# A change to a kernel

A Trainium2 kernel in Tile. Each change is traced through the code before it is run; then its result is given, and at the end why.

## The reference

~~~python
import numpy as np
import jax
import jax.numpy as jnp
def _softmax(x, axis=-1):
    return jax.nn.softmax(x, axis=axis)
def _gelu(x):
    return jax.nn.gelu(x, approximate=True)
def _silu(x):
    return jax.nn.silu(x)
def _sigmoid(x):
    return jax.nn.sigmoid(x)
def _layernorm(x, axis=-1, eps=1e-05):
    m = jnp.mean(x, axis=axis, keepdims=True)
    v = jnp.var(x, axis=axis, keepdims=True)
    return (x - m) / jnp.sqrt(v + eps)
def _scatter_add(tgt, idx, src, axis=0):
    return tgt.at[idx].add(src)
def _segment_sum(src, seg, n):
    return jax.ops.segment_sum(src, seg, n)
kernel_name = 'mk_prb_d1_jaxref_r4_b26716'
def setup_inputs(seed: int=0):
    np.random.seed(seed)
    _w = jnp.asarray
    def _L0_attn_setup():
        import jax, jax.numpy as jnp
        import numpy as np
        import math
        D_MODEL = 512
        NUM_HEADS = 16
        HEAD_DIM = D_MODEL // NUM_HEADS
        key = jax.random.key(seed)
        k_x, k_wqkv, k_bqkv, k_wo, k_bo = jax.random.split(key, 5)
        B, S = (2, 512)
        scale = 1.0 / math.sqrt(D_MODEL)
        return {'x': jax.random.normal(k_x, (B, S, D_MODEL), dtype=jnp.float32), 'w_qkv': jax.random.normal(k_wqkv, (3 * D_MODEL, D_MODEL), dtype=jnp.float32) * scale, 'b_qkv': jax.random.normal(k_bqkv, (3 * D_MODEL,), dtype=jnp.float32) * 0.01, 'w_out': jax.random.normal(k_wo, (D_MODEL, D_MODEL), dtype=jnp.float32) * scale, 'b_out': jax.random.normal(k_bo, (D_MODEL,), dtype=jnp.float32) * 0.01}
    _L0_attn_in = _L0_attn_setup()
    def _L0_ffn_setup():
        import jax, jax.numpy as jnp
        import numpy as np
        HIDDEN = 512
        INTER = 1408
        B, S = (2, 512)
        def _ternary(key, shape):
            return jax.random.randint(key, shape, -1, 2).astype(jnp.float32)
        key = jax.random.key(seed)
        ks = jax.random.split(key, 7)
        x = jax.random.normal(ks[0], (B, S, HIDDEN), dtype=jnp.float32)
        gate_w = _ternary(ks[1], (INTER, HIDDEN))
        up_w = _ternary(ks[2], (INTER, HIDDEN))
        down_w = _ternary(ks[3], (HIDDEN, INTER))
        gate_s = jax.random.uniform(ks[4], (INTER,), minval=0.01, maxval=0.1, dtype=jnp.float32)
        up_s = jax.random.uniform(ks[5], (INTER,), minval=0.01, maxval=0.1, dtype=jnp.float32)
        down_s = jax.random.uniform(ks[6], (HIDDEN,), minval=0.01, maxval=0.1, dtype=jnp.float32)
        return {'x': x, 'gate_w': gate_w, 'up_w': up_w, 'down_w': down_w, 'gate_s': gate_s, 'up_s': up_s, 'down_s': down_s}
    _L0_ffn_in = _L0_ffn_setup()
    _d = {'L0_attn_x': _L0_attn_in['x'], 'L0_attn_w_qkv': _L0_attn_in['w_qkv'], 'L0_attn_b_qkv': _L0_attn_in['b_qkv'], 'L0_attn_w_out': _L0_attn_in['w_out'], 'L0_attn_b_out': _L0_attn_in['b_out'], 'L0_ffn_gate_w': _L0_ffn_in['gate_w'], 'L0_ffn_up_w': _L0_ffn_in['up_w'], 'L0_ffn_down_w': _L0_ffn_in['down_w'], 'L0_ffn_gate_s': _L0_ffn_in['gate_s'], 'L0_ffn_up_s': _L0_ffn_in['up_s'], 'L0_ffn_down_s': _L0_ffn_in['down_s']}
    _x0 = _d['L0_attn_x']
    _d['L0_attn_x'] = jax.random.normal(jax.random.fold_in(jax.random.key(seed), 1), (16, 512, 512), dtype=_x0.dtype)
    del _x0
    return _d
def reference(L0_attn_x, L0_attn_w_qkv, L0_attn_b_qkv, L0_attn_w_out, L0_attn_b_out, L0_ffn_gate_w, L0_ffn_up_w, L0_ffn_down_w, L0_ffn_gate_s, L0_ffn_up_s, L0_ffn_down_s):
    def _L0_attn_ref(x, w_qkv, b_qkv, w_out, b_out):
        import jax, jax.numpy as jnp
        import numpy as np
        import math
        D_MODEL = 512
        NUM_HEADS = 16
        HEAD_DIM = D_MODEL // NUM_HEADS
        B, S, D = x.shape
        H, Hd = (NUM_HEADS, HEAD_DIM)
        qkv = jnp.einsum('bsd,ed->bse', x, w_qkv) + b_qkv
        qkv = qkv.reshape(B, S, 3, H, Hd)
        q = jnp.transpose(qkv[:, :, 0], (0, 2, 1, 3))
        k = jnp.transpose(qkv[:, :, 1], (0, 2, 1, 3))
        v = jnp.transpose(qkv[:, :, 2], (0, 2, 1, 3))
        scores = jnp.einsum('bhqd,bhkd->bhqk', q, k) / math.sqrt(Hd)
        causal = jnp.triu(jnp.full((S, S), -jnp.inf, dtype=scores.dtype), k=1)
        scores = scores + causal[None, None]
        attn = jax.nn.softmax(scores, axis=-1)
        out = jnp.einsum('bhqk,bhkd->bhqd', attn, v)
        out = jnp.transpose(out, (0, 2, 1, 3)).reshape(B, S, D)
        return jnp.einsum('bsd,ed->bse', out, w_out) + b_out
    def _L0_ffn_ref(x, gate_w, up_w, down_w, gate_s, up_s, down_s):
        import jax, jax.numpy as jnp
        import numpy as np
        HIDDEN = 512
        INTER = 1408
        B, S = (2, 512)
        def _ternary(key, shape):
            return jax.random.randint(key, shape, -1, 2).astype(jnp.float32)
        b, s, h = x.shape
        xf = x.reshape(b * s, h)
        g = jnp.einsum('th,ih->ti', xf, gate_w) * gate_s
        u = jnp.einsum('th,ih->ti', xf, up_w) * up_s
        hdn = jax.nn.silu(g) * u
        out = jnp.einsum('ti,hi->th', hdn, down_w) * down_s
        return out.reshape(b, s, -1)
    x = L0_attn_x
    xn = _layernorm(x, axis=-1)
    x = x + _L0_attn_ref(xn, L0_attn_w_qkv, L0_attn_b_qkv, L0_attn_w_out, L0_attn_b_out) + _L0_ffn_ref(xn, L0_ffn_gate_w, L0_ffn_up_w, L0_ffn_down_w, L0_ffn_gate_s, L0_ffn_up_s, L0_ffn_down_s)
    return x
_drawn_inputs = setup_inputs
def setup_inputs(seed=0):
    import zlib
    import numpy as np
    out = dict(_drawn_inputs(seed))
    spreads = {}
    factors = {'L0_attn_b_qkv': 8.0, 'L0_attn_b_out': 8.0}
    for name, (base, spread) in spreads.items():
        noise = np.random.default_rng([zlib.crc32(name.encode()), seed]).standard_normal(out[name].shape)
        drawn = base * np.exp(spread * noise) if base else spread * noise
        out[name] = jnp.asarray(drawn.astype(out[name].dtype))
    for name, factor in factors.items():
        out[name] = (out[name] * factor).astype(out[name].dtype)
    return out
~~~

## The kernel

This version passes the check below.

~~~python
import math
from contextlib import ExitStack
import concourse.bass as bass
import concourse.tile as tile
from concourse import mybir
from concourse.masks import make_identity
from concourse._compat import with_exitstack
F16 = mybir.dt.float16
F32 = mybir.dt.float32
I32 = mybir.dt.int32
AF = mybir.ActivationFunctionType
ALU = mybir.AluOpType
AX = mybir.AxisListType
PSUM = bass.MemoryType.PSUM
NB, S, D = 16, 512, 512
H, HD = 16, 32
I = 1408
P = 128
KC = D // P
IC = I // P
NT = S // P
NG = H // 4
EPS = 1e-5
KROW = 99
def newton_rsqrt(nc, y, v, t):
    yi = y.bitcast(I32)
    nc.vector.tensor_scalar(yi, v.bitcast(I32), 1, None, ALU.logical_shift_right)
    nc.vector.tensor_scalar(yi, yi, -1, 0x5F3759DF, ALU.mult, ALU.add)
    for _ in range(3):
        nc.vector.scalar_tensor_tensor(t, v, -0.5, y, ALU.mult, ALU.mult)
        nc.vector.tensor_tensor(t, t, y, ALU.mult)
        nc.vector.scalar_tensor_tensor(y, t, 1.5, y, ALU.add, ALU.mult)
@with_exitstack
def fast_path(ctx, tc, good, x, wqkvT, bqk, bv, woT, bo, wgT, wuT, wdT, gs, us, dsc, out):
    nc = tc.nc
    pool = lambda name, **kw: ctx.enter_context(tc.tile_pool(name=name, bufs=1, **kw))
    cp = pool("const")
    wk = pool("work")
    pp = pool("psum", space=PSUM)
    def tmp32(name, tag="tmp32", bufs=4):
        return wk.tile([P, 512], F32, tag=tag, name=name, bufs=bufs)
    def tmp16(name):
        return wk.tile([P, 512], F16, tag="tmp16", name=name, bufs=4)
    def mm(name, dt=F32):
        return pp.tile([P, 512], dt, tag="mm", name=name, bufs=3)
    ident = cp.tile([P, P], F32, name="ident")
    make_identity(nc, ident)
    ident16 = cp.tile([P, P], F16, name="ident16")
    nc.vector.tensor_copy(ident16, ident)
    sel = cp.tile([32, 4, P], F16, name="sel")
    sel16 = cp.tile([32, 16], F32, name="sel16")
    nc.vector.tensor_tensor(sel16, ident[0:32, 0:16], ident[0:32, 16:32], ALU.add)
    nc.vector.tensor_copy(
        sel.rearrange("p i (j d) -> p (i j) d", j=4), sel16.unsqueeze(2).to_broadcast([32, 16, 32])
    )
    mask = cp.tile([P, 512], mybir.dt.bfloat16, name="mask")
    nc.gpsimd.memset(mask, 0.0)
    nc.gpsimd.affine_select(
        mask[:, 384:512], mask[:, 384:512], [[-1, P]], ALU.is_ge, -1e30, base=0, channel_multiplier=1
    )
    bqk_c = cp.tile([P, 8], F32, name="bqk_c")
    bv_b = cp.tile([P, 512], F32, name="bv_b")
    bo_b = cp.tile([P, 512], F32, name="bo_b")
    ds_b = cp.tile([P, 512], F32, name="ds_b")
    gt_c = cp.tile([P, IC], F32, name="gt_c")
    gu_c = cp.tile([P, IC], F32, name="gu_c")
    flags = cp.tile([P, 48], F32, name="flags")
    vmin = cp.tile([P, NT], F32, name="vmin")
    nc.gpsimd.memset(vmin, 3e38)
    def absmax(col, src, axis=AX.X):
        nc.vector.tensor_reduce(flags[:, col : col + 1], src, axis, ALU.max, apply_absolute_value=True)
    def small_constants():
        nc.sync.dma_start(bqk_c, bqk)
        nc.sync.dma_start(bv_b, bv.partition_broadcast(P))
        gsus = tmp32("gsus", "r32", 1)
        gs_c, us_c = gsus[:, 0:IC], gsus[:, IC : 2 * IC]
        nc.sync.dma_start(gs_c, gs)
        nc.sync.dma_start(us_c, us)
        nc.sync.dma_start(bo_b, bo.partition_broadcast(P))
        nc.sync.dma_start(ds_b, dsc.partition_broadcast(P))
        nc.vector.tensor_scalar(bqk_c[:, 0:4], bqk_c[:, 0:4], 16.0 / math.sqrt(HD), None, ALU.mult)
        nc.vector.tensor_scalar(bqk_c[:, 4:8], bqk_c[:, 4:8], 8.0, None, ALU.mult)
        nc.vector.tensor_scalar(bv_b, bv_b, 32.0, None, ALU.mult)
        absmax(42, bqk_c[:, 0:4])
        absmax(43, bqk_c[:, 4:8])
        absmax(44, bv_b)
        absmax(45, gs_c)
        absmax(46, us_c)
        nc.vector.tensor_scalar(gt_c, gs_c, 2.0 ** -11, None, ALU.mult)
        nc.vector.scalar_tensor_tensor(gu_c, gs_c, 2.0 ** -17, us_c, ALU.mult, ALU.mult)
    NS = 2
    QSt = [cp.tile([P, 4, 512], F16, name=f"QS{n}") for n in range(NS)]
    KSt = [cp.tile([P, 4, 512], F16, name=f"KS{n}") for n in range(NS)]
    for n in range(NS):
        nc.gpsimd.memset(KSt[n][96:99], 2.0 ** -9)
        nc.gpsimd.memset(KSt[n][96:98], 4.0)
        nc.gpsimd.memset(KSt[n][96:97], 8192.0)
    wq_h = cp.tile([P, KC, 3 * D], F16, name="wq_h")
    wq_l = cp.tile([P, KC, 3 * D], F16, name="wq_l")
    wo_h = cp.tile([P, KC, D], F16, name="wo_h")
    wo_l = cp.tile([P, KC, D], F16, name="wo_l")
    wg = cp.tile([P, KC, I], F16, name="wg")
    wu = cp.tile([P, KC, I], F16, name="wu")
    wd = cp.tile([P, IC, D], F16, name="wd")
    stage_tags = (["tmp32"] * 4 + ["y"] * 4 + ["p32"] * 3 + ["xr"]) * 2
    stage_bufs = dict(tmp32=4, y=4, p32=3, xr=1)
    def load_split(src, h, l, name, tag):
        t = tmp32(name, tag, stage_bufs[tag])
        nc.sync.dma_start(t, src)
        nc.scalar.mul(h, t, 256.0)
        nc.vector.scalar_tensor_tensor(l, t, 256.0, h, ALU.mult, ALU.subtract)
    def load_wqkv(part):
        cols = slice(part * 512, part * 512 + 512)
        for kc in range(KC):
            load_split(
                wqkvT[kc * P : (kc + 1) * P, cols], wq_h[:, kc, cols], wq_l[:, kc, cols], f"wq_{part}_{kc}",
                stage_tags.pop(0),
            )
    def load_wo(kc):
        load_split(woT[kc * P : (kc + 1) * P, :], wo_h[:, kc, :], wo_l[:, kc, :], f"wo_{kc}", "y")
    def load_gu(c0):
        c1 = min(c0 + 512, I)
        for dst, src in ((wg, wgT), (wu, wuT)):
            nc.gpsimd.dma_start(dst[:, :, c0:c1], src[:, c0:c1].rearrange("(k p) f -> p k f", p=P))
    def load_wd(i0, i1):
        nc.gpsimd.dma_start(
            wd[:, i0:i1, :], wdT[i0 * P : i1 * P, :].rearrange("(k p) f -> p k f", p=P)
        )
    events = []
    def at(when, fn, *a):
        events.append((when, len(events), fn, a))
    def late(fn, *a):
        with tc.issue_after(last["rowmax"].ins):
            fn(*a)
    class Fill:
        def __init__(self):
            self.items, self.total = [], 0.0
        def pe(self, dur, fn, *a):
            self.items.append((dur, fn, a))
            self.total += dur
        def after(self, lag, fn, *a):
            self.items.append((None, fn, a, lag))
        def place(self, t0, length):
            t, k = t0, length / max(self.total, 1e-9)
            for it in self.items:
                if it[0] is None:
                    at(t + it[3], it[1], *it[2])
                else:
                    at(t, it[1], *it[2])
                    t += it[0] * k
    def mm_group(f, ps, ops, piece=4):
        n = len(ops)
        def run(k0, k1):
            for k in range(k0, k1):
                l, r = ops[k]()
                nc.tensor.matmul(ps(), l, r, start=(k == 0), stop=(k == n - 1))
        for k0 in range(0, n, piece):
            k1 = min(k0 + piece, n)
            f.pe(0.2135 * (k1 - k0), run, k0, k1)
    class Lazy:
        def __init__(self, make):
            self.make, self.t = make, None
        def __call__(self):
            if self.t is None:
                self.t = self.make()
            return self.t
    st = [dict() for _ in range(NB)]
    grp = {}
    last = {}
    def ln_load(b):
        s = st[b]
        s["xs"] = []
        for tb in range(NT):
            xc = wk.tile([P, 512], F32, tag="xc", name=f"xc_{b}_{tb}", bufs=4)
            nc.sync.dma_start(xc, x[b, tb * P : (tb + 1) * P, :])
            s["xs"].append(xc)
        s["mv"] = wk.tile([P, NT, 2], F32, tag="mv", name=f"mv_{b}", bufs=2)
        s["bs"] = wk.tile([P, NT, 6], F32, tag="bs", name=f"bs_{b}", bufs=1)
    def ln_stat(b, tb):
        s = st[b]
        nc.vector.bn_stats(s["bs"][:, tb, :], s["xs"][tb])
        nc.vector.bn_aggr(s["mv"][:, tb, :], s["bs"][:, tb, :])
    def ln_rstd(b):
        s = st[b]
        v, y, t = (wk.tile([P, NT], F32, tag="ln_" + n, name=f"ln_{n}_{b}", bufs=1) for n in "vyt")
        nc.vector.tensor_scalar(v, s["mv"][:, :, 1], EPS, 2.0 ** -20, ALU.add, ALU.mult)
        nc.vector.tensor_tensor(vmin, vmin, s["mv"][:, :, 1], ALU.min)
        newton_rsqrt(nc, y, v, t)
        s["rstd"] = y
    def ln_norm(b, tb):
        s = st[b]
        xc = s["xs"][tb]
        nc.vector.tensor_scalar(
            xc, xc, s["mv"][:, tb, 0:1], s["rstd"][:, tb : tb + 1], ALU.subtract, ALU.mult
        )
    def ln_tr(f, b, kc):
        s = st[b]
        ps = Lazy(lambda: mm(f"lnT_{b}_{kc}"))
        def tr():
            if kc == 0:
                s["xh"] = wk.tile([P, KC, 512], F16, tag="xh", name=f"xh_{b}", bufs=2)
                s["xl"] = wk.tile([P, KC, 512], F16, tag="xl", name=f"xl_{b}", bufs=2)
            for tb in range(NT):
                nc.tensor.transpose(
                    ps()[:, tb * P : (tb + 1) * P], s["xs"][tb][:, kc * P : (kc + 1) * P], ident
                )
        f.pe(0.45, tr)
        f.after(0.3, lambda: nc.scalar.copy(s["xh"][:, kc, :], ps()))
        f.after(1.0, lambda: nc.vector.tensor_tensor(s["xl"][:, kc, :], ps(), s["xh"][:, kc, :], ALU.subtract))
    def qk_proj(f, b, g, which):
        s = st[b]
        off = which * 512 + g * P
        nm = f"{b}_{g}_{which}"
        ps = Lazy(lambda: mm("qk_" + nm))
        t = Lazy(lambda: tmp32("qkt_" + nm))
        h = Lazy(lambda: tmp16("qkh_" + nm))
        l = Lazy(lambda: tmp16("qkl_" + nm))
        mm_group(
            f,
            ps,
            [
                (lambda w=w, xx=xx, kc=kc: (w[:, kc, off : off + P], s[xx][:, kc, :]))
                for w, xx in ((wq_h, "xh"), (wq_h, "xl"), (wq_l, "xh"))
                for kc in range(KC)
            ],
        )
        sc = 2.0 ** -14 / math.sqrt(HD) if which == 0 else 2.0 ** -15
        bias = bqk_c[:, 4 * which + g : 4 * which + g + 1]
        f.after(0.3, lambda: nc.scalar.activation(t(), ps(), AF.Identity, bias=bias, scale=sc))
        f.after(1.2, lambda: nc.vector.tensor_copy(h(), t()))
        f.after(1.8, lambda: nc.gpsimd.tensor_tensor(l(), t(), h(), ALU.subtract))
        s[("qk", g, which)] = (h, l)
    def qk_place(b, g):
        slot = (b * NG + g) % NS
        for which in (0, 1):
            h, l = st[b].pop(("qk", g, which))
            dst = (QSt if which == 0 else KSt)[slot]
            order = (h, h, l) if which == 0 else (h, l, h)
            for r, src in enumerate(order):
                nc.sync.dma_start(dst[32 * r : 32 * r + 32], src())
    def v_proj(f, b, tb):
        s = st[b]
        ps = Lazy(lambda: mm(f"v_{b}_{tb}"))
        t = Lazy(lambda: tmp32(f"vt_{b}_{tb}"))
        if tb == 0:
            s["vh"] = Lazy(lambda: wk.tile([P, NT, 512], F16, tag="vh", name=f"vh_{b}", bufs=2))
            s["vl"] = Lazy(lambda: wk.tile([P, NT, 512], F16, tag="vl", name=f"vl_{b}", bufs=2))
        mm_group(
            f,
            ps,
            [
                (lambda w=w, xx=xx, kc=kc: (s[xx][:, kc, tb * P : (tb + 1) * P], w[:, kc, 1024:1536]))
                for xx, w in (("xh", wq_h), ("xh", wq_l), ("xl", wq_h))
                for kc in range(KC)
            ],
        )
        def cast():
            nc.vector.scalar_tensor_tensor(t(), ps(), 2.0 ** -13, bv_b, ALU.mult, ALU.add)
            nc.vector.tensor_copy(s["vh"]()[:, tb, :], t())
        f.after(0.3, cast)
        f.after(
            1.5, lambda: nc.gpsimd.tensor_tensor(s["vl"]()[:, tb, :], t(), s["vh"]()[:, tb, :], ALU.subtract)
        )
    def s1_step(when, b, g, j, i):
        slot = (b * NG + g) % NS
        c = j * 4 + i
        n = (i + 1) * P
        ps = Lazy(lambda: pp.tile([P, 512], F32, tag="s1", name=f"s1_{b}_{g}_{j}_{i}", bufs=2))
        d = grp[(b, g)]
        def score():
            nc.tensor.matmul(
                ps()[:, :n],
                QSt[slot][0:96, j, i * P : (i + 1) * P],
                KSt[slot][0:96, j, 0:n],
                start=True,
                stop=True,
            )
        def rowmax():
            last["rowmax"] = nc.vector.tensor_tensor_reduce(
                ps()[:, :n], ps()[:, :n], mask[:, 512 - n :], -(2.0 ** -7), 3e38, ALU.add, ALU.min,
                d["negm"]()[:, c : c + 1],
            )
        def rowsum():
            nc.scalar.activation(
                ps()[:, :n], ps()[:, :n], AF.Exp, bias=d["negm"]()[:, c : c + 1], scale=-1.0,
                accum_out=d["den"]()[:, c : c + 1],
            )
        at(when, score)
        at(when + 0.35, rowmax)
        at(when + 0.55 + 0.15 + 0.001 * n, rowsum)
    def s1_fin(when, b, g):
        slot = (b * NG + g) % NS
        d = grp[(b, g)]
        nm = f"{b}_{g}"
        pc = Lazy(lambda: wk.tile([P, 80], F16, tag="pc", name="pc_" + nm, bufs=1))
        ps = Lazy(lambda: pp.tile([P, 512], F16, tag="s2", name="mT_" + nm, bufs=2))
        mT = Lazy(lambda: wk.tile([80, P], F16, tag="mT", name="mTs_" + nm, bufs=2))
        def pieces():
            p, negm, den = pc(), d["negm"](), d["den"]()
            r1 = wk.tile([P, 16], F32, tag="r1", name="r1_" + nm, bufs=1)
            r2 = wk.tile([P, 16], F32, tag="r2", name="r2_" + nm, bufs=1)
            rd = wk.tile([P, 16], F32, tag="rd", name="rd_" + nm, bufs=1)
            nc.vector.tensor_scalar(p[:, 32:48], negm, 2.0 ** -6, None, ALU.mult)
            nc.vector.scalar_tensor_tensor(r1, p[:, 32:48], -64.0, negm, ALU.mult, ALU.add)
            nc.vector.tensor_scalar(p[:, 48:64], r1, 32.0, None, ALU.mult)
            nc.vector.scalar_tensor_tensor(r2, p[:, 48:64], -(2.0 ** -5), r1, ALU.mult, ALU.add)
            nc.vector.tensor_scalar(p[:, 64:80], r2, 2.0 ** 16, None, ALU.mult)
            nc.vector.reciprocal(
                rd.rearrange("p (i j) -> p j i", i=4), den.rearrange("p (j i) -> p j i", i=4)
            )
            nc.vector.tensor_scalar(p[:, 0:16], rd, 512.0, None, ALU.mult)
            nc.vector.scalar_tensor_tensor(p[:, 16:32], rd, 512.0, p[:, 0:16], ALU.mult, ALU.subtract)
        def place():
            nc.vector.tensor_copy(mT(), ps()[:80, :P])
            nc.sync.dma_start(QSt[slot][96:99].rearrange("p j (i c) -> p (j i) c", i=4), mT()[32:80])
            d["rT"] = mT()[0:32]
        at(when, pieces)
        at(when + 1.2, lambda: nc.tensor.transpose(ps()[:80, :P], pc(), ident16))
        at(when + 1.5, place)
    def s2_step(when, b, g, kb, js):
        d = grp[(b, g)]
        slot = (b * NG + g) % NS
        nm = f"{b}_{g}_{kb}_{js[0]}"
        n = S - kb * P
        w = n * len(js)
        ps = Lazy(lambda: pp.tile([P, 512], F32, tag="s2", name="s2_" + nm, bufs=2))
        p32 = Lazy(lambda: tmp32("p_" + nm, "p32", 3))
        ph = Lazy(lambda: wk.tile([P, 512], F16, tag="ph", name="ph_" + nm, bufs=7))
        pl = Lazy(lambda: wk.tile([P, 512], F16, tag="pl", name="pl_" + nm, bufs=7))
        def score():
            for u, j in enumerate(js):
                nc.tensor.matmul(
                    ps()[:, u * n : (u + 1) * n],
                    KSt[slot][0:KROW, j, kb * P : (kb + 1) * P],
                    QSt[slot][0:KROW, j, kb * P : 512],
                    start=True,
                    stop=True,
                )
        def causal():
            dg = p32()[:, :w].rearrange("p (u n) -> p u n", n=n)[:, :, 0:P]
            nc.gpsimd.affine_select(
                dg, dg, [[0, len(js)], [1, P]], ALU.is_ge, 0.0, base=0, channel_multiplier=-1
            )
        at(when, score)
        at(when + 0.35, lambda: nc.scalar.activation(p32()[:, :w], ps()[:, :w], AF.Exp, scale=2.0 ** -7))
        at(when + 0.95, causal)
        at(when + 1.5, lambda: nc.scalar.mul(ph()[:, :w], p32()[:, :w], 2.0 ** 15))
        at(
            when + 2.1,
            lambda: nc.vector.scalar_tensor_tensor(
                pl()[:, :w], p32()[:, :w], 2.0 ** 15, ph()[:, :w], ALU.mult, ALU.subtract
            ),
        )
        for u, j in enumerate(js):
            d[("p", kb, j)] = tuple(
                (lambda z=z, u=u: z()[:, u * n : (u + 1) * n]) for z in (ph, pl)
            )
    def av_step(when, b, g, kb):
        d = grp[(b, g)]
        def run(ps_i, vn, pi):
            for j in range(4):
                f = g * P + j * 32
                nc.tensor.matmul(
                    d["av"]()[j * 32 : (j + 1) * 32, kb * P : 512],
                    st[b][vn]()[:, kb, f : f + 32],
                    d[("p", kb, j)][pi](),
                    start=(kb == 0 and ps_i == 0),
                    stop=(kb == 3 and ps_i == 2),
                    skip_group_check=True,
                )
        for ps_i, (vn, pi) in enumerate((("vh", 0), ("vl", 0), ("vh", 1))):
            at(when + 0.3 * ps_i, run, ps_i, vn, pi)
    def av_fin(when, b, g):
        d = grp[(b, g)]
        nm = f"{b}_{g}"
        R = Lazy(lambda: pp.tile([P, 512], F32, tag="s2", name="R_" + nm, bufs=2))
        r = Lazy(lambda: tmp32("Rs_" + nm, "r32", 1))
        oh = Lazy(lambda: wk.tile([P, 512], F16, tag="oh", name="oh_" + nm, bufs=5))
        ol = Lazy(lambda: wk.tile([P, 512], F16, tag="ol", name="ol_" + nm, bufs=5))
        def spread():
            for i in range(4):
                nc.tensor.matmul(R()[:, i * P : (i + 1) * P], sel[:, i, :], d["rT"], start=True, stop=True)
        at(when - 1.3, spread)
        at(when - 0.9, lambda: nc.scalar.copy(r(), R()))
        at(
            when + 0.3,
            lambda: nc.vector.scalar_tensor_tensor(r(), d["av"](), 2.0 ** -24, r(), ALU.mult, ALU.mult),
        )
        at(when + 1.2, lambda: nc.scalar.copy(oh(), r()))
        at(when + 1.9, lambda: nc.gpsimd.tensor_tensor(ol(), r(), oh(), ALU.subtract))
        st[b][("o", g)] = (oh, ol)
    def ffn_chunk(f, b, ic):
        s = st[b]
        nm = f"{b}_{ic}"
        pg = Lazy(lambda: mm("g_" + nm))
        pu = Lazy(lambda: mm("u_" + nm))
        t = Lazy(lambda: tmp32("ft_" + nm))
        hh = Lazy(lambda: wk.tile([P, 512], F16, tag="hh", name="hh_" + nm, bufs=11))
        hl = Lazy(lambda: wk.tile([P, 512], F16, tag="hl", name="hl_" + nm, bufs=11))
        s[("hd", ic)] = (hh, hl)
        ops = lambda w: [
            (lambda xx=xx, kc=kc: (w[:, kc, ic * P : (ic + 1) * P], s[xx][:, kc, :]))
            for kc in range(KC)
            for xx in ("xh", "xl")
        ]
        mm_group(f, pg, ops(wg))
        f.after(0.3, lambda: nc.scalar.activation(t(), pg(), AF.Tanh, scale=gt_c[:, ic : ic + 1]))
        f.after(1.1, lambda: nc.vector.scalar_tensor_tensor(t(), t(), 1.0, pg(), ALU.add, ALU.mult))
        mm_group(f, pu, ops(wu))
        f.after(
            0.3,
            lambda: nc.vector.scalar_tensor_tensor(t(), pu(), gu_c[:, ic : ic + 1], t(), ALU.mult, ALU.mult),
        )
        f.after(1.2, lambda: nc.scalar.copy(hh(), t()))
        f.after(2.0, lambda: nc.gpsimd.tensor_tensor(hl(), t(), hh(), ALU.subtract))
    def down_tile(f, b, tb):
        s = st[b]
        ps = Lazy(lambda: mm(f"dn_{b}_{tb}"))
        xr = Lazy(lambda: wk.tile([P, 512], F32, tag="xr", name=f"xr_{b}_{tb}", bufs=1))
        y = Lazy(lambda: wk.tile([P, 512], F32, tag="y", name=f"y_{b}_{tb}", bufs=4))
        s[("y", tb)] = y
        f.after(0.0, lambda: nc.sync.dma_start(xr(), x[b, tb * P : (tb + 1) * P, :]))
        f.after(2.5, lambda: nc.gpsimd.tensor_tensor(xr(), xr(), bo_b, ALU.add))
        mm_group(
            f,
            ps,
            [
                (lambda ic=ic, u=u: (s[("hd", ic)][u]()[:, tb * P : (tb + 1) * P], wd[:, ic, :]))
                for ic in range(IC)
                for u in range(2)
            ],
        )
        f.after(
            0.3, lambda: nc.vector.scalar_tensor_tensor(y(), ps(), 2.0 ** -4, ds_b, ALU.mult, ALU.mult)
        )
        f.after(1.1, lambda: nc.gpsimd.tensor_tensor(y(), y(), xr(), ALU.add))
    def out_tile(f, b, tb):
        s = st[b]
        ps = Lazy(lambda: mm(f"op_{b}_{tb}"))
        mm_group(
            f,
            ps,
            [
                (lambda g=g, u=u, w=w: (s[("o", g)][u]()[:, tb * P : (tb + 1) * P], w[:, g, :]))
                for g in range(NG)
                for u, w in ((0, wo_h), (0, wo_l), (1, wo_h))
            ],
        )
        f.after(
            0.3,
            lambda: nc.vector.scalar_tensor_tensor(
                s[("y", tb)](), ps(), 2.0 ** -13, s[("y", tb)](), ALU.mult, ALU.add
            ),
        )
        f.after(1.2, lambda: nc.sync.dma_start(out[b, tb * P : (tb + 1) * P, :], s[("y", tb)]()))
    exact_src = [
        (w, src, kc, c0, min(512, I - c0))
        for w, src in ((wg, wgT), (wu, wuT))
        for kc in range(KC)
        for c0 in (0, 512, 1024)
    ] + [(wd, wdT, ic, 0, 512) for ic in range(IC)]
    def weight_exact(k):
        w, src, a, c0, n = exact_src[k]
        t = wk.tile([P, 512], F32, tag="xr", name=f"exact_{k}", bufs=1)
        nc.sync.dma_start(t[:, :n], src[a * P : (a + 1) * P, c0 : c0 + n])
        nc.vector.scalar_tensor_tensor(
            t[:, :n], t[:, :n], 1.0, w[:, a, c0 : c0 + n], ALU.mult, ALU.not_equal,
            accum_out=flags[:, k : k + 1],
        )
    ranges = cp.tile([P, 44], F32, name="ranges")
    rng_src = [(wq_h, kc, 512 * k) for k in range(3) for kc in range(KC)]
    rng_src += [(wo_h, kc, 0) for kc in range(KC)]
    rng_cols = {38: (0, 4), 39: (4, 8), 40: (8, 12), 41: (12, 16)}
    for col, w in ((35, wg), (36, wu), (37, wd)):
        k0 = len(rng_src)
        if w is wd:
            rng_src += [(w, ic, 0) for ic in range(IC)]
        else:
            rng_src += [(w, kc, c0) for kc in range(KC) for c0 in (0, 704)]
        rng_cols[col] = (k0, len(rng_src))
    def weight_range(k):
        w, a, c0 = rng_src[k]
        n = 704 if (w is wg or w is wu) else 512
        nc.vector.tensor_reduce(
            ranges[:, k : k + 1], w[:, a, c0 : c0 + n], AX.X, ALU.max, apply_absolute_value=True
        )
    def count_good():
        for col, (k0, k1) in rng_cols.items():
            nc.vector.tensor_reduce(flags[:, col : col + 1], ranges[:, k0:k1], AX.X, ALU.max)
        nc.vector.tensor_reduce(flags[:, 47:48], vmin, AX.X, ALU.min, negate=True)
        ps = mm("flagT")
        nc.tensor.transpose(ps[:48, :P], flags, ident)
        m = cp.tile([48, 1], F32, name="flag_max")
        nc.vector.tensor_reduce(m, ps[:48, :P], AX.X, ALU.max)
        ps1 = mm("flagR")
        nc.tensor.transpose(ps1[:1, :48], m, ident[:48, :48])
        lim = tmp32("limits")[:1, :144].rearrange("o (k n) -> o k n", k=3)
        lo, hi, ok = lim[:, 0, :], lim[:, 1, :], lim[:, 2, :]
        nc.gpsimd.memset(lo, -3e38)
        nc.gpsimd.memset(lo[:, 38:42], 4.0)
        nc.gpsimd.memset(lo[:, 45:47], 2.0 ** -6)
        nc.gpsimd.memset(hi, 0.0)
        nc.gpsimd.memset(hi[:, 35:38], 1.0)
        nc.gpsimd.memset(hi[:, 38:42], 256.0)
        nc.gpsimd.memset(hi[:, 42:43], 64 * 16.0 / math.sqrt(HD))
        nc.gpsimd.memset(hi[:, 43:44], 64 * 8.0)
        nc.gpsimd.memset(hi[:, 44:45], 64 * 32.0)
        nc.gpsimd.memset(hi[:, 45:47], 0.12)
        nc.gpsimd.memset(hi[:, 47:48], -(2.0 ** -40))
        nc.vector.tensor_tensor(lo, ps1[:1, :48], lo, ALU.is_ge)
        nc.vector.tensor_tensor(hi, ps1[:1, :48], hi, ALU.is_le)
        nc.vector.tensor_tensor(ok, lo, hi, ALU.mult)
        nc.vector.tensor_reduce(lo[:, 0:1], ok, AX.X, ALU.add)
        nc.vector.tensor_copy(good, lo[:, 0:1])
    NSLOT = NB * NG
    def attention_slot(s, t0, T):
        if s + 1 < NSLOT:
            b, g = divmod(s + 1, NG)
            nm = f"{b}_{g}"
            grp[(b, g)] = dict(
                negm=Lazy(lambda: wk.tile([P, 16], F32, tag="negm", name="negm_" + nm, bufs=2)),
                den=Lazy(lambda: wk.tile([P, 16], F32, tag="den", name="den_" + nm, bufs=2)),
                av=Lazy(lambda: pp.tile([P, 512], F32, tag="av", name="av_" + nm, bufs=1)),
            )
            for k in range(16):
                s1_step(t0 + T * 0.84 * k / 16, b, g, k // 4, k % 4)
            s1_fin(t0 + T * 0.84 + 1.2, b, g)
        if s >= 0:
            b, g = divmod(s, NG)
            t = t0 + 2.0
            dt = T * 0.80 / 11
            for kb in range(4):
                per = (1, 1, 2, 4)[kb]
                for j in range(0, 4, per):
                    s2_step(t, b, g, kb, tuple(range(j, j + per)))
                    t += dt
                av_step(t - dt + 3.4, b, g, kb)
            av_fin(t - dt + 4.7, b, g)
            if s + 2 < NSLOT:
                at(t - dt + 0.6, qk_place, *divmod(s + 2, NG))
    def fillers(s):
        f = Fill()
        b, g = divmod(s, NG)
        if s + 2 < NSLOT:
            for which in (0, 1):
                qk_proj(f, *divmod(s + 2, NG), which)
        if g == 1 and b > 0:
            for tb in range(NT):
                out_tile(f, b - 1, tb)
                if b + 1 < NB:
                    ln_tr(f, b + 1, tb)
        if g == 1 and b == 0:
            for kc in range(KC):
                ln_tr(f, b + 1, kc)
        for ic in (range(2 if b == 0 else 0, 6), range(6, 8), range(8, IC), ())[g]:
            ffn_chunk(f, b, ic)
        if g == 2 and b + 1 < NB:
            for tb in range(NT):
                v_proj(f, b + 1, tb)
        if g == 3:
            for tb in range(NT):
                down_tile(f, b, tb)
        return f
    ln_load(0)
    load_wqkv(0)
    load_wqkv(1)
    small_constants()
    for tb in range(NT):
        ln_stat(0, tb)
    ln_rstd(0)
    for tb in range(NT):
        ln_norm(0, tb)
    load_wqkv(2)
    for c0 in (0, 512, 1024):
        load_gu(c0)
    for i0 in (0, 4, 8):
        load_wd(i0, min(i0 + 4, IC))
    f = Fill()
    for kc in range(KC):
        ln_tr(f, 0, kc)
    f.pe(1.5, lambda: None)
    for which in (0, 1):
        qk_proj(f, 0, 0, which)
    f.after(3.5, qk_place, 0, 0)
    f.place(0.0, f.total)
    start = f.total
    f = Fill()
    for which in (0, 1):
        qk_proj(f, 0, 1, which)
    f.after(3.5, qk_place, 0, 1)
    for tb in range(NT):
        v_proj(f, 0, tb)
    for ic in range(2):
        ffn_chunk(f, 0, ic)
    f.place(start, f.total + 2.3)
    attention_slot(-1, start + 3.7, f.total + 1.6)
    start += f.total + 5.3
    for kc in range(KC):
        at(start + 10 + 10 * kc, load_wo, kc)
    for s in range(NSLOT):
        b, g = divmod(s, NG)
        f = fillers(s)
        T = f.total + 7.4
        attention_slot(s, start, T)
        f.place(start, T)
        if g == 0 and b + 1 < NB:
            at(start, ln_load, b + 1)
            for tb in range(NT):
                at(start + 8 + 4 * tb, late, ln_stat, b + 1, tb)
            at(start + 24, late, ln_rstd, b + 1)
            for tb in range(NT):
                at(start + 26 + 2 * tb, late, ln_norm, b + 1, tb)
        if s >= 8 and s - 8 < len(rng_src):
            at(start + 0.5 * T, late, weight_range, s - 8)
        k = s - 8 - s // 4 + 2
        if s >= 8 and g < 3 and k < len(exact_src):
            at(start + 0.25 * T, late, weight_exact, k)
        if s == NSLOT - 2:
            at(start, count_good)
        start += T
    f = Fill()
    for tb in range(NT):
        out_tile(f, NB - 1, tb)
    f.place(start + 3.0, 12.0)
    events.sort(key=lambda e: e[:2])
    with tc.manual_schedule(engines={mybir.EngineType.PE}):
        for _, _, fn, a in events:
            fn(*a)
@with_exitstack
def general_path(ctx, tc, x, wqkvT, bqk, bv, woT, bo, wgT, wuT, wdT, gs, us, dsc, out):
    nc = tc.nc
    pool = lambda name, n, **kw: ctx.enter_context(tc.tile_pool(name=name, bufs=n, **kw))
    cp, wk, tp = pool("g_const", 1), pool("g_work", 1), pool("g_tmp", 2)
    pp = pool("g_psum", 2, space=PSUM)
    mm = lambda name: pp.tile([P, 512], F32, tag="mm", name=name)
    ident = cp.tile([P, P], F32, name="g_ident")
    make_identity(nc, ident)
    mask = cp.tile([P, 512], F32, name="g_mask")
    nc.gpsimd.memset(mask, 0.0)
    nc.gpsimd.affine_select(
        mask[:, 384:512], mask[:, 384:512], [[-1, P]], ALU.is_ge, -3e38, base=0, channel_multiplier=1
    )
    wq_s = cp.tile([P, KC, 3 * D], F32, name="g_wq")
    wo_s = cp.tile([P, KC, D], F32, name="g_wo")
    wg_s = cp.tile([P, KC, I], F32, name="g_wg")
    wu_s = cp.tile([P, KC, I], F32, name="g_wu")
    wd_s = cp.tile([P, IC, D], F32, name="g_wd")
    for dst, src in ((wq_s, wqkvT), (wo_s, woT), (wg_s, wgT), (wu_s, wuT), (wd_s, wdT)):
        nc.sync.dma_start(dst, src.rearrange("(k p) f -> p k f", p=P))
    b_c = cp.tile([P, 8], F32, name="g_bqk")
    gs_c = cp.tile([P, IC], F32, name="g_gs")
    us_c = cp.tile([P, IC], F32, name="g_us")
    for dst, src in ((b_c, bqk), (gs_c, gs), (us_c, us)):
        nc.sync.dma_start(dst, src)
    bv_b = cp.tile([P, 512], F32, name="g_bv")
    bo_b = cp.tile([P, 512], F32, name="g_bo")
    ds_b = cp.tile([P, 512], F32, name="g_ds")
    for dst, src in ((bv_b, bv), (bo_b, bo), (ds_b, dsc)):
        nc.sync.dma_start(dst, src.partition_broadcast(P))
    with tc.For_i(0, NB, 1) as b:
        xT = wk.tile([P, KC, 512], F32, name="g_xT")
        qk = wk.tile([P, 8, 512], F32, name="g_qk")
        v = wk.tile([P, NT, 512], F32, name="g_v")
        o = wk.tile([P, KC, 512], F32, name="g_o")
        hd = wk.tile([P, IC, 512], F32, name="g_hd")
        for tb in range(NT):
            xc = tp.tile([P, 512], F32, name=f"g_x{tb}", tag="t")
            nc.sync.dma_start(xc, x[bass.ds(b, 1), tb * P : (tb + 1) * P, :].rearrange("o p f -> (o p) f"))
            bs = tp.tile([P, 6], F32, name=f"g_bs{tb}", tag="bs")
            mv = tp.tile([P, 2], F32, name=f"g_mv{tb}", tag="mv")
            r = tp.tile([P, 3], F32, name=f"g_r{tb}", tag="r")
            nc.vector.bn_stats(bs, xc)
            nc.vector.bn_aggr(mv, bs)
            nc.vector.tensor_scalar(r[:, 0:1], mv[:, 1:2], EPS, None, ALU.add)
            newton_rsqrt(nc, r[:, 1:2], r[:, 0:1], r[:, 2:3])
            nc.vector.tensor_scalar(xc, xc, mv[:, 0:1], r[:, 1:2], ALU.subtract, ALU.mult)
            ps = mm(f"g_tr{tb}")
            for kc in range(KC):
                nc.tensor.transpose(ps[:, kc * P : (kc + 1) * P], xc[:, kc * P : (kc + 1) * P], ident)
            nc.scalar.copy(
                xT[:, :, tb * P : (tb + 1) * P], ps.rearrange("p (k n) -> p k n", k=KC)
            )
        for c in range(8):
            ps = mm(f"g_qk{c}")
            for kc in range(KC):
                nc.tensor.matmul(
                    ps, wq_s[:, kc, c * P : (c + 1) * P], xT[:, kc, :], start=(kc == 0), stop=(kc == KC - 1)
                )
            nc.scalar.activation(qk[:, c, :], ps, AF.Identity, bias=b_c[:, c : c + 1])
        for tb in range(NT):
            ps = mm(f"g_v{tb}")
            for kc in range(KC):
                nc.tensor.matmul(
                    ps,
                    xT[:, kc, tb * P : (tb + 1) * P],
                    wq_s[:, kc, 2 * D : 3 * D],
                    start=(kc == 0),
                    stop=(kc == KC - 1),
                )
            nc.vector.tensor_tensor(v[:, tb, :], ps, bv_b, ALU.add)
        for c in range(KC):
            av = pp.tile([P, 512], F32, tag="av", name=f"g_av{c}")
            for j in range(4):
                rows = slice(32 * j, 32 * j + 32)
                for i in range(NT):
                    n = (i + 1) * P
                    tag = f"{c}_{j}_{i}"
                    ps = mm(f"g_s{tag}")
                    nc.tensor.matmul(
                        ps[:, :n],
                        qk[rows, c, i * P : (i + 1) * P],
                        qk[rows, 4 + c, 0:n],
                        start=True,
                        stop=True,
                        tile_position=(32 * j, 0),
                    )
                    sc = tp.tile([P, 512], F32, tag="t", name=f"g_sc{tag}")
                    m = tp.tile([P, 2], F32, tag="m", name=f"g_m{tag}")
                    nc.vector.scalar_tensor_tensor(
                        sc[:, :n], ps[:, :n], 1.0 / math.sqrt(HD), mask[:, 512 - n :], ALU.mult, ALU.add
                    )
                    nc.vector.tensor_reduce(m[:, 0:1], sc[:, :n], AX.X, ALU.max, negate=True)
                    nc.scalar.activation(
                        sc[:, :n], sc[:, :n], AF.Exp, bias=m[:, 0:1], accum_out=m[:, 1:2]
                    )
                    nc.vector.reciprocal(m[:, 1:2], m[:, 1:2])
                    nc.vector.tensor_scalar(sc[:, :n], sc[:, :n], m[:, 1:2], None, ALU.mult)
                    pt = mm(f"g_pt{tag}")
                    for kb in range(i + 1):
                        nc.tensor.transpose(
                            pt[:, kb * P : (kb + 1) * P], sc[:, kb * P : (kb + 1) * P], ident
                        )
                    pT = tp.tile([P, 512], F32, tag="pT", name=f"g_pT{tag}")
                    nc.scalar.copy(pT[:, :n], pt[:, :n])
                    for kb in range(i + 1):
                        nc.tensor.matmul(
                            av[rows, i * P : (i + 1) * P],
                            v[:, kb, c * P + 32 * j : c * P + 32 * j + 32],
                            pT[:, kb * P : (kb + 1) * P],
                            start=(kb == 0),
                            stop=(kb == i),
                            skip_group_check=True,
                        )
            nc.vector.tensor_copy(o[:, c, :], av)
        for ic in range(IC):
            pss = []
            for nm, w in (("g", wg_s), ("u", wu_s)):
                ps = mm(f"g_f{nm}{ic}")
                for kc in range(KC):
                    nc.tensor.matmul(
                        ps, w[:, kc, ic * P : (ic + 1) * P], xT[:, kc, :], start=(kc == 0), stop=(kc == KC - 1)
                    )
                pss.append(ps)
            t = tp.tile([P, 512], F32, tag="t", name=f"g_t{ic}")
            e = tp.tile([P, 512], F32, tag="pT", name=f"g_e{ic}")
            nc.vector.tensor_scalar(t, pss[0], gs_c[:, ic : ic + 1], 0.5, ALU.mult, ALU.mult)
            nc.scalar.activation(e, t, AF.Tanh)
            nc.vector.scalar_tensor_tensor(t, e, 1.0, t, ALU.add, ALU.mult)
            nc.vector.scalar_tensor_tensor(hd[:, ic, :], pss[1], us_c[:, ic : ic + 1], t, ALU.mult, ALU.mult)
        for tb in range(NT):
            tok = slice(tb * P, (tb + 1) * P)
            ps = mm(f"g_dn{tb}")
            for ic in range(IC):
                nc.tensor.matmul(ps, hd[:, ic, tok], wd_s[:, ic, :], start=(ic == 0), stop=(ic == IC - 1))
            po = mm(f"g_op{tb}")
            for kc in range(KC):
                nc.tensor.matmul(po, o[:, kc, tok], wo_s[:, kc, :], start=(kc == 0), stop=(kc == KC - 1))
            y = tp.tile([P, 512], F32, tag="t", name=f"g_y{tb}")
            xr = tp.tile([P, 512], F32, tag="pT", name=f"g_xr{tb}")
            nc.sync.dma_start(xr, x[bass.ds(b, 1), tok, :].rearrange("o p f -> (o p) f"))
            nc.vector.tensor_tensor(xr, xr, bo_b, ALU.add)
            nc.vector.tensor_tensor(xr, po, xr, ALU.add)
            nc.vector.tensor_tensor(y, ps, ds_b, ALU.mult)
            nc.vector.tensor_tensor(y, y, xr, ALU.add)
            nc.sync.dma_start(out[bass.ds(b, 1), tok, :].rearrange("o p f -> (o p) f"), y)
def _program(tc, a, out):
    nc = tc.nc
    pick = lambda q, bq: (a["x"], a[q], a[bq]) + tuple(
        a[k] for k in ("bv", "woT", "bo", "wgT", "wuT", "wdT", "gs", "us", "dsc")
    )
    with tc.tile_pool(name="flag", bufs=1) as fp:
        good = fp.tile([1, 1], I32, name="good")
        fast_path(tc, good, *pick("wqkvP", "bqkP"), out)
        n = nc.values_load(good, min_val=0, max_val=48)
        with tc.If(n < 48):
            general_path(tc, *pick("wqkvT", "bqk"), out)
def kernel(**inputs):
    import numpy as np
    import concourse.bacc as bacc
    from concourse.bass_utils import run_bass_kernel_spmd
    a = {k.split("_", 1)[1]: np.asarray(v) for k, v in inputs.items()}
    def perm(w):
        qk = w[:1024].reshape(8, 4, 32, -1).swapaxes(1, 2).reshape(1024, -1)
        return np.concatenate([qk, w[1024:].reshape(512, -1)], 0)
    bq = a["attn_b_qkv"]
    feeds = [
        ("x", a["attn_x"]),
        ("wqkvP", perm(a["attn_w_qkv"]).T),
        ("wqkvT", a["attn_w_qkv"].T),
        ("bqkP", perm(bq)[:1024].reshape(8, 128).T),
        ("bqk", bq[:1024].reshape(8, 128).T),
        ("bv", bq[1024:]),
        ("woT", a["attn_w_out"].T),
        ("bo", a["attn_b_out"]),
        ("wgT", a["ffn_gate_w"].T),
        ("wuT", a["ffn_up_w"].T),
        ("wdT", a["ffn_down_w"].T),
        ("gs", a["ffn_gate_s"].reshape(IC, P).T),
        ("us", a["ffn_up_s"].reshape(IC, P).T),
        ("dsc", a["ffn_down_s"]),
    ]
    nc = bacc.Bacc("TRN2", target_bir_lowering=False, num_devices=1)
    arrays, aps = {}, []
    for (name, v) in feeds:
        v = np.ascontiguousarray(v)
        arrays["in_" + name] = v
        aps.append(nc.dram_tensor("in_" + name, v.shape, mybir.dt.from_np(v.dtype), kind="ExternalInput").ap())
    o = nc.dram_tensor("out_0", (NB, S, D), F32, kind="ExternalOutput").ap()
    with tile.TileContext(nc, schedule_with_timeline_sim=True) as tc:
        _program(tc, dict(zip((n for n, _ in feeds), aps)), o)
    r = run_bass_kernel_spmd(nc, [arrays], core_ids=[0])
    return r.results[0]["out_0"]
~~~

## The check

Each version is built for the chip and then run in the instruction-level simulator with its race detector on. The run must end, and the outputs must be finite and agree with the reference within bounds. A version can fail by a data race, a semaphore race, a deadlock, NaN or inf, wrong values, a read of memory that it has not written, or a refusal by the build. The simulator fills memory that was never written with NaN and refuses most reads of bytes that still belong to an earlier tile. Tile gives a tile its slot at its first write; tiles of one tag take their slots in the order in which the code first writes them, while other ready work may be reordered; a deadlock over slots is found when the kernel is built. The race detector takes semaphore waits and drains, with what follows from them, as order. Queue order serves between TensorE's matmuls and transposes, except in the row-tile case below; on another engine it does not order a compute instruction's write after an earlier compute instruction's read, whatever the distance. It also counts as data races, when nothing orders them, two engines on one PSUM bank and 32-partition quadrant, reads included; two matmuls from different row tiles of one tiling mode into one bank and quadrant; and two Pool instructions in which different Q7 cores both read or both write the same 16 partitions, the cores being counted from each operand's start partition. A wait on an engine's compute instruction covers its earlier compute instructions. Most reads of SBUF or PSUM bytes last written under another tensor's name are refused, padding included.

## Change 1, to the kernel above

~~~diff
--- before.py
+++ after.py
@@ -148,14 +148,15 @@
                 else:
                     at(t, it[1], *it[2])
                     t += it[0] * k
-    def mm_group(f, ps, ops, piece=4):
+    def mm_group(f, ps, ops, piece=4, first=0, last=None):
         n = len(ops)
         def run(k0, k1):
             for k in range(k0, k1):
                 l, r = ops[k]()
                 nc.tensor.matmul(ps(), l, r, start=(k == 0), stop=(k == n - 1))
-        for k0 in range(0, n, piece):
-            k1 = min(k0 + piece, n)
+        last = n if last is None else last
+        for k0 in range(first, last, piece):
+            k1 = min(k0 + piece, last)
             f.pe(0.2135 * (k1 - k0), run, k0, k1)
     class Lazy:
         def __init__(self, make):
@@ -419,8 +420,8 @@
         xr = Lazy(lambda: wk.tile([P, 512], F32, tag="xr", name=f"xr_{b}_{tb}", bufs=1))
         y = Lazy(lambda: wk.tile([P, 512], F32, tag="y", name=f"y_{b}_{tb}", bufs=4))
         s[("y", tb)] = y
-        f.after(0.0, lambda: nc.sync.dma_start(xr(), x[b, tb * P : (tb + 1) * P, :]))
-        f.after(2.5, lambda: nc.gpsimd.tensor_tensor(xr(), xr(), bo_b, ALU.add))
+        f.after(3.2, lambda: nc.sync.dma_start(xr(), x[b, tb * P : (tb + 1) * P, :]))
+        f.after(5.8, lambda: nc.gpsimd.tensor_tensor(xr(), xr(), bo_b, ALU.add))
         mm_group(
             f,
             ps,
@@ -433,26 +434,30 @@
         f.after(
             0.3, lambda: nc.vector.scalar_tensor_tensor(y(), ps(), 2.0 ** -4, ds_b, ALU.mult, ALU.mult)
         )
-        f.after(1.1, lambda: nc.gpsimd.tensor_tensor(y(), y(), xr(), ALU.add))
-    def out_tile(f, b, tb):
-        s = st[b]
-        ps = Lazy(lambda: mm(f"op_{b}_{tb}"))
-        mm_group(
-            f,
-            ps,
-            [
-                (lambda g=g, u=u, w=w: (s[("o", g)][u]()[:, tb * P : (tb + 1) * P], w[:, g, :]))
-                for g in range(NG)
-                for u, w in ((0, wo_h), (0, wo_l), (1, wo_h))
-            ],
-        )
-        f.after(
-            0.3,
-            lambda: nc.vector.scalar_tensor_tensor(
-                s[("y", tb)](), ps(), 2.0 ** -13, s[("y", tb)](), ALU.mult, ALU.add
-            ),
-        )
-        f.after(1.2, lambda: nc.sync.dma_start(out[b, tb * P : (tb + 1) * P, :], s[("y", tb)]()))
+        f.after(1.3, lambda: nc.gpsimd.tensor_tensor(y(), y(), xr(), ALU.add))
+    def out_tile(f, b, tb, tag="mm", upto=NG):
+        s = st[b]
+        bufs = 3 if tag == "mm" else 2
+        ps = Lazy(lambda: pp.tile([P, 512], F32, tag=tag, name=f"op_{b}_{tb}", bufs=bufs))
+        ops = [
+            (lambda g=g, u=u, w=w: (s[("o", g)][u]()[:, tb * P : (tb + 1) * P], w[:, g, :]))
+            for g in range(NG)
+            for u, w in ((0, wo_h), (0, wo_l), (1, wo_h))
+        ]
+        def finish(f):
+            if upto < NG:
+                mm_group(f, ps, ops, first=3 * upto)
+            f.after(
+                0.3,
+                lambda: nc.vector.scalar_tensor_tensor(
+                    s[("y", tb)](), ps(), 2.0 ** -13, s[("y", tb)](), ALU.mult, ALU.add
+                ),
+            )
+            f.after(1.2, lambda: nc.sync.dma_start(out[b, tb * P : (tb + 1) * P, :], s[("y", tb)]()))
+        mm_group(f, ps, ops, last=3 * upto)
+        if upto < NG:
+            return finish
+        finish(f)
     exact_src = [
         (w, src, kc, c0, min(512, I - c0))
         for w, src in ((wg, wgT), (wu, wuT))
@@ -523,21 +528,21 @@
                 av=Lazy(lambda: pp.tile([P, 512], F32, tag="av", name="av_" + nm, bufs=1)),
             )
             for k in range(16):
-                s1_step(t0 + T * 0.84 * k / 16, b, g, k // 4, k % 4)
-            s1_fin(t0 + T * 0.84 + 1.2, b, g)
+                s1_step(t0 + T * 0.81 * k / 16, b, g, k // 4, k % 4)
+            s1_fin(t0 + T * 0.81 + 1.43, b, g)
         if s >= 0:
             b, g = divmod(s, NG)
-            t = t0 + 2.0
-            dt = T * 0.80 / 11
+            t = t0 + 1.75
+            dt = T * 0.73 / 11
             for kb in range(4):
                 per = (1, 1, 2, 4)[kb]
                 for j in range(0, 4, per):
                     s2_step(t, b, g, kb, tuple(range(j, j + per)))
                     t += dt
-                av_step(t - dt + 3.4, b, g, kb)
-            av_fin(t - dt + 4.7, b, g)
+                av_step(t - dt + 4.62, b, g, kb)
+            av_fin(t - dt + 4.62 + 1.93, b, g)
             if s + 2 < NSLOT:
-                at(t - dt + 0.6, qk_place, *divmod(s + 2, NG))
+                at(t - dt + 0.59, qk_place, *divmod(s + 2, NG))
     def fillers(s):
         f = Fill()
         b, g = divmod(s, NG)
@@ -552,7 +557,8 @@
         if g == 1 and b == 0:
             for kc in range(KC):
                 ln_tr(f, b + 1, kc)
-        for ic in (range(2 if b == 0 else 0, 6), range(6, 8), range(8, IC), ())[g]:
+        cuts = (3, 6, 8, IC, IC) if b == 0 else (0, 6, 8, IC, IC) if b + 1 < NB else (0, 5, 6, IC, IC)
+        for ic in range(cuts[g], cuts[g + 1]):
             ffn_chunk(f, b, ic)
         if g == 2 and b + 1 < NB:
             for tb in range(NT):
@@ -560,7 +566,11 @@
         if g == 3:
             for tb in range(NT):
                 down_tile(f, b, tb)
+            if b == NB - 1:
+                for tb in range(NT):
+                    ends.append(out_tile(f, b, tb, "s1" if tb < 2 else "mm", NG - 1))
         return f
+    ends = []
     ln_load(0)
     load_wqkv(0)
     load_wqkv(1)
@@ -590,10 +600,10 @@
     f.after(3.5, qk_place, 0, 1)
     for tb in range(NT):
         v_proj(f, 0, tb)
-    for ic in range(2):
+    for ic in range(3):
         ffn_chunk(f, 0, ic)
     f.place(start, f.total + 2.3)
-    attention_slot(-1, start + 3.7, f.total + 1.6)
+    attention_slot(-1, start + 8.0, f.total - 2.0)
     start += f.total + 5.3
     for kc in range(KC):
         at(start + 10 + 10 * kc, load_wo, kc)
@@ -619,11 +629,11 @@
             at(start, count_good)
         start += T
     f = Fill()
-    for tb in range(NT):
-        out_tile(f, NB - 1, tb)
-    f.place(start + 3.0, 12.0)
+    for fn in ends:
+        fn(f)
+    f.place(start + 3.0, f.total)
     events.sort(key=lambda e: e[:2])
-    with tc.manual_schedule(engines={mybir.EngineType.PE}):
+    with tc.manual_schedule(engines={mybir.EngineType.PE, mybir.EngineType.SP}):
         for _, _, fn, a in events:
             fn(*a)
 @with_exitstack
~~~

### Trace

1. Hunks in order.
 - `mm_group` gains `first`/`last`; the local `last` shadows the dict only inside this function.
 - `down_tile`: xr load at lag 3.2, bias add at 5.8, final add at 1.3 (tags `xr`, `y`).
 - `out_tile` gains `tag`, `upto`, `finish`; PSUM tag `s1` or `mm`.
 - `attention_slot`: times of s1, s2, av, `qk_place` shift.
 - `fillers`: FFN cuts become (3,6,8,11,11) for b=0, (0,6,8,11,11) for the middle, (0,5,6,11,11) for the last batch; the last g=3 slot adds partial out tiles.
 - Prologue: three FFN chunks instead of two; slot -1 starts at `start + 8.0`.
 - Tail: `ends` finished after the loop.
 - `manual_schedule` also covers SP.

2. `mm_group`. With `upto=NG`, `last=12=n`: pieces 0-4, 4-8, 8-12, start at k=0, stop at k=11. With `upto=3`: 0-4, 4-8, 8-9, then `first=9`: 9-12, stop at 11. One start and one stop per tile. `run` does not use `last`. The later `last["rowmax"]` still names the dict of `fast_path`.

3. `down_tile`. Does the bias add stay ahead of the final add in code? A tile has 22 matmuls, 4.697. In a usual g=3 slot the total is 5.124+18.788=23.9, T=31.3, k=1.31, so a tile spans 6.15. Load 3.2, bias 5.8, y write 6.45, final add 7.45; the next load is at 6.15+3.2=9.35. For b=15: total 26.5, T=33.9, k=1.28, span 6.0, final add 7.3. The order holds, and `xr` with one buffer is reused only after its last reader. `weight_exact` uses it at 0.25T of g<3 slots, past the previous tile's final add at +1.3 into the next slot.

4. PSUM in the tail. Tags: mm 3, s1 2, s2 2, av 1, eight banks as before. In slot 63 `s + 1 < NSLOT` is false, so no s1 step runs and both s1 slots come free after slot 62. op_2 and op_3 take mm slots after dn_0..dn_3, and nothing asks for mm later. Heads g=0..2 are in code by then: g=2's `ol` falls near 2.0 into slot 63, the out tiles near 24. Head g=3's `ol` comes at about 32.7; the finish is placed at T+3.0=36.9. Closed by `mm_group(f, ps, ops, first=3 * upto)` in that late Fill.

5. `attention_slot`. With the smallest T near 21.2, dt=1.41. ph has 7 buffers: step 7's ph write is 4dt+1.5=7.1 after step 3's time, and kb=0's last av run is at 4.62+0.6=5.22, so the reader is in code first. `pl` at +2.1 precedes av at +4.62. Last rowsum 0.759T+1.21 precedes `pieces` at 0.81T+1.43. `place` at 0.81T+2.93 precedes the next slot's first s2 score at T+1.75. The av read at +6.85 follows its last run at +5.22. `qk_place` at +0.59 follows the last s2 score. These hold.

6. Prologue. The second Fill has total 5.124+10.248+10.248=25.6, k=1.09. `qk_place(0,0)` sits at start+3.5, and the next tmp16 write at 2.79+1.2=3.99, so four tmp16 buffers suffice. Slot -1 scores start at start+8.0, after that placement. Its s1_fin place is at about start+30.0, before slot 0's s2 at about 32.6.

7. SP in code order: can a DMA block one that its own release needs? `ln_load`, `load_wo`, `qk_place`, `place`, xr loads, out stores and exact loads each wait on readers or writers earlier in the code. No reader in that chain waits on a later SP DMA. No cycle appears.

8. FFN cuts. b=0: chunks 0-2 in the prologue, then 3-5, 6-7, 8-10; all eleven once. The other cuts also cover 0-10. But the slot lengths change, and fixed-time events sit beside them:
`at(start + 26 + 2 * tb, late, ln_norm, b + 1, tb)`. Are these still before the `ln_tr` of batch b+1, placed by the next slot's Fill?

9. Slot 0: qk 24 matmuls, 5.124; three chunks of 16, 10.248; total 15.372, T=22.772. Formerly four chunks gave T=26.19. Slot 1: 5.124 + 4×0.45 + 2×3.416 = 13.756, T=21.156, k=1.538. In slot 1 with b=0, `ln_tr(f, b + 1, kc)` comes straight after the qk matmuls, at 5.124×1.538=7.88. Counted from slot 0's start:
 - ln_tr kc=0: 22.772+7.880=30.65
 - kc=1: 30.65+0.69=31.34
 - kc=2: 32.04; kc=3: 32.73
 - ln_norm(1, tb): 26, 28, 30, 32.
Formerly kc=0 came at 34.07, after 32. Now kc=0 and kc=1 sort before `ln_norm(1, 3)`.

10. Consequence. `tr()` transposes `s["xs"][tb][:, kc * P : (kc + 1) * P]` for all four tb. For tb=3, kc=0 and 1 the tile still holds raw x when the code emits the transpose. Tile takes dependencies from emission order, so the in-place norm becomes a write after that read: ordered, hence no race, no unwritten bytes. Is raw x close enough to the normalized x? No: `tensor_scalar(v, ..., EPS, 2.0 ** -20, ALU.add, ALU.mult)` makes rstd 1024 times larger, and the scales 2^-11, 2^-14 and so on assume that factor. Raw x is about 1024 times too small, so for batch 1, tokens 384-511, channels 0-255 practically vanish. q, k, v and the FFN of those tokens lose half their input. All values stay finite.

11. Other batches: g=0 with six chunks gives T=20.5+5.12+7.4=33.0, past 32, and their `ln_tr` comes later still. Batch 15 is normalized in slot 56, of the same length. Only batch 1 is hit. `ln_stat` (to 20) and `ln_rstd` (24) still precede its norms. No flag in `count_good` looks at this, so the general path does not rescue it.

12. Weighing. No cycle, space or race fault shows in the printed lines. The riskiest other access, the s1 banks reused by the last out tiles, is closed by `if s + 1 < NSLOT`. The misplaced transposes are fixed by event arithmetic on every schedule, and they put 128 whole tokens grossly off. The forecast is finite wrong values.

Verdict before the run: it gives wrong values (chance of passing: 4 in 100).

### Result

The version gave wrong values.

~~~text
output 0 (16, 512, 512): relative error 9.771e-02 (under 2e-2 is asked for); farthest at (1, 465, 321): -0.5176120400428772 for -8.663789749145508
~~~

## Trying a fix

Steps 9 and 10 found this fault. The farthest element (1, 465, 321) is in batch 1, token 465, inside 384-511, and 9.771e-02 is the whole output's error. `ln_norm(1, 3)` must be emitted before 30.65; its event line decides that, leaving the new FFN cuts alone.

~~~diff
--- before.py
+++ after.py
@@ -620,5 +620,5 @@
             at(start + 24, late, ln_rstd, b + 1)
             for tb in range(NT):
-                at(start + 26 + 2 * tb, late, ln_norm, b + 1, tb)
+                at(start + 25 + 1.5 * tb, late, ln_norm, b + 1, tb)
         if s >= 8 and s - 8 < len(rng_src):
             at(start + 0.5 * T, late, weight_range, s - 8)
~~~

The norms now fall at 25, 26.5, 28 and 29.5, after `ln_rstd` at 24 and before the first transpose of batch 1 at 30.65. In later batches the gap only widens. No tile or count changes. One batch-1 block of 128 tokens is 1/64 of the output, which fits an error near 0.1, so a large second fault is unlikely; a small one could still be hidden. Chance of passing: 94 in 100.

The patched version passed the check.

The run confirms the order cure in the simulator; the patched version was not run on a chip. All four norms are now emitted before their transposes, by a real change of program order, and every part of the change stays. It gives up up to 2.5 of event time between load and norm. The offsets stay fixed, with a margin of 1.15. Delaying `ln_tr` for `b == 0` would be another place.

## Why change 1 failed

The rule is in the code and in Tile's tracking: dependencies follow emission order, so a norm emitted after a transpose merely waits for that read, and the transpose gets the data from before it. A chip would execute the same program and give the same wrong data (not run).

Before the change, four FFN chunks made slot 0 T = 26.188, which put the first transpose of slot 1 past the last norm.

The trace in hindsight. The forecast of finite wrong values was right. Steps 9 and 10 decide it, and their event times recount correctly. Step 11's claim that only batch 1 is hit also recounts. Step 7 asserts rather than traces the absence of an SP cycle; the patched version keeps SP in `manual_schedule` and the reused `s1` banks and passes, which settles both doubts for the check.

To carry over. When a change moves work between slots whose length is computed, recompute every event still placed at a fixed offset against its consumers in later slots, above all where a slot became shorter: an in-place write emitted after its reader is ordered, but the reader gets the old data.
